# A change to a kernel

A Trainium2 kernel in raw Bass. Each change is traced through the code before it is run; then its result is given, and at the end why.

## The inputs

From the reference program:

~~~python
kernel_name = 'mk_adj_ffn_d1_adj_r2_e8e964'
~~~

The reference program's inputs, by name, type and shape:

~~~text
x: float32 [32, 256, 128]
adj: float32 [32, 256, 256]
nodemask: float32 [32, 256]
L0_gnn_W: float32 [128, 128]
L0_gnn_b: float32 [128]
L0_gnn_a1: float32 [128]
L0_gnn_a2: float32 [128]
L0_gnn_att_b: float32 []
L0_ffn_gate_w: float32 [128, 16]
L0_ffn_gate_b: float32 [16]
L0_ffn_w1: float32 [16, 128, 256]
L0_ffn_b1: float32 [16, 256]
L0_ffn_w2: float32 [16, 256, 128]
L0_ffn_b2: float32 [16, 128]
L0_ffn_gamma: float32 [128]
L0_ffn_beta: float32 [128]
~~~

## The kernel

This version passes the check below. Parts that the changes do not touch are left out, as marked.

~~~python
from contextlib import ExitStack
import concourse.bass as bass
from concourse import mybir
F32 = mybir.dt.float32
BF16 = mybir.dt.bfloat16
I32 = mybir.dt.int32
U32 = mybir.dt.uint32
ALU = mybir.AluOpType
ACT = mybir.ActivationFunctionType
AX = mybir.AxisListType.X
P = 128
D = 128
GRAPHS, NODES = 32, 256
TPG = NODES // P
PAIRS = GRAPHS // 2
TPP = 2 * TPG
TILES = GRAPHS * TPG
TOKENS = GRAPHS * NODES
XCHUNKS = ((0, 4), (4, 16), (16, 32), (32, 48), (48, 64))
TPX = max(hi - lo for lo, hi in XCHUNKS)
EXPERTS, HID, TOPK = 16, 256, 2
FC = HID // P
BT = 256
TPB = BT // P
IN_RING = 8
RING = 4
NBLK = -(-(TOKENS * TOPK // BT + EXPERTS) // IN_RING) * IN_RING
BTURNS = NBLK // IN_RING
CAP = TOKENS + BT
PAD_ROW = EXPERTS * CAP
TO, WEIGHT, FIRST = D, D + 1, D + 2
RW = D + 3
B1, B2 = HID + FC * D, HID + FC * D + FC
WCOLS = B2 + D
HA = D + 2
GT = 4
GROUPS = TILES // GT
CRING = 4
CTURNS = GROUPS // CRING
DVE_FROM = 3
LOOP_FROM, LOOP_TO = 4, PAIRS - 2
SCATTERS = TPP * TOPK
EPS = 1e-5
def begun(turn, ago=1):
    return not isinstance(turn, int) or turn >= ago
def valid(pair):
    return not isinstance(pair, int) or 0 <= pair < PAIRS
def build(nc, x, adj, nodemask, gnn_w, gnn_b, gnn_a1, gnn_a2, att_b, gate_w, gate_b, experts, gamma, beta, out):
    ctx = ExitStack()
    with ctx:
        def sb(name, shape, dt=F32):
            return ctx.enter_context(nc.sbuf_tensor(name, shape, dt))
        def sem(name):
            return ctx.enter_context(nc.semaphore(name))
        sorted_x = nc.dram_tensor("sorted_x", (PAD_ROW + BT, RW), F32, kind="Internal").ap()
        token_y = nc.dram_tensor("token_y", (TOKENS * TOPK, D), F32, kind="Internal").ap()
        ident = sb("ident", [P, P])
        before = sb("before", [P, P], BF16)
# ... lines 59 to 62 left out
        iota_e = sb("iota_e", [P, EXPERTS])
# ... lines 64 to 75 left out
        gate_w_sb = sb("gate_w_sb", [D, EXPERTS])
        gate_b_bc = sb("gate_b_bc", [P, EXPERTS])
        gamma_bc = sb("gamma_bc", [P, D])
        beta_bc = sb("beta_bc", [P, D])
        mask_t = sb("mask_t", [P, TILES])
        mask_sq = sb("mask_sq", [P, TILES])
        xmid = sb("xmid", [P, TILES, D])
        mv1 = sb("mv1", [P, TILES, 2])
        rs1 = sb("rs1", [P, TILES])
# ... lines 85 to 93 left out
        den = sb("den", [P, 4, 2, TPG])
        st2 = sb("st2", [P, TPP, 6])
        mv2 = sb("mv2", [P, TPP, 2])
        rs2 = sb("rs2", [P, 4, TPP])
        lead = sb("lead", [P, TPP])
        xrow = sb("xrow", [P, 2, TOPK, TPP, RW])
        xn2 = sb("xn2", [P, TPP, D])
        xn2T = sb("xn2T", [P, TPP * P])
        logits = sb("logits", [P, TPP, EXPERTS])
        m8 = sb("m8", [P, TPP, 8])
        i8 = sb("i8", [P, TPP, 8], U32)
        onehot = sb("onehot", [P, TPP, TOPK, EXPERTS])
        chosen = sb("chosen", [P, TPP, EXPERTS], BF16)
        count = sb("count", [P, EXPERTS])
        row_of = sb("row_of", [P, TPP, EXPERTS])
        picked = sb("picked", [P, TPP, TOPK, EXPERTS])
        rows = sb("rows", [P, 2, TPP, TOPK], I32)
        cnt_i = sb("cnt_i", [P, 2, EXPERTS], I32)
        nblk = sb("nblk", [P, EXPERTS])
# ... lines 113 to 123 left out
        y_row = sb("y_row", [P, RING, TPB], I32)
        got = sb("got", [P, CRING, GT, TOPK, D])
        y = sb("y", [P, CRING, GT, D])
        st3 = sb("st3", [P, CRING, GT, 6])
# ... lines 128 to 131 left out
        psum = ctx.enter_context(nc.psum_tensor("psum", [P, 8, 512], F32))
# ... lines 133 to 135 left out
        h_v = h_ps[:, 0:TPG * HA].rearrange("p (t c) -> p t c", c=HA)
        gate_v = route_ps[:, 0:TPP * EXPERTS].rearrange("p (t e) -> p t e", e=EXPERTS)
        rank_v = route_ps[:, TPP * EXPERTS:2 * TPP * EXPERTS].rearrange("p (t e) -> p t e", e=EXPERTS)
        total_v = route_ps[:, 2 * TPP * EXPERTS:(2 * TPP + 1) * EXPERTS]
        weights_in, consts_in, late_in = sem("weights_in"), sem("consts_in"), sem("late_in")
        const_done = sem("const_done")
        pool_step, dve_step = sem("pool_step"), sem("dve_step")
# ... lines 143 to 147 left out
        adjT_g, h_g, s1_done, h_sb_g, sig_g, att_g = (
            sem("adjT_g"), sem("h_g"), sem("s1_done"), sem("h_sb_g"), sem("sig_g"), sem("att_g"))
        agg_g, xmid_done = sem("agg_g"), sem("xmid_done")
        stats2, rstd2_done, xn2_done, xrow_done = sem("stats2"), sem("rstd2_done"), sem("xn2_done"), sem("xrow_done")
        x_kept = sem("x_kept")
        x2T_done, x2T_copied, gate_done = sem("x2T_done"), sem("x2T_copied"), sem("gate_done")
        chosen_done, rank_done, rows_done = sem("chosen_done"), sem("rank_done"), sem("rows_done")
        scattered = [sem(f"scattered{p}") for p in range(2)]
        fill_done, table_cols, table_ps, table_done, filled = (
# ... lines 157 to 165 left out
        res_out = [sem(f"res_out{q}") for q in range(CRING)]
        pool_passed, dve_passed, sp_passed = sem("pool_passed"), sem("dve_passed"), sem("sp_passed")
        def free_after(i, slot):
            return 16 * SCATTERS * ((i - slot) // 2)
        x_v = x.rearrange("g (t p) c -> p (g t) c", p=P)
        out_v = out.rearrange("g (t p) c -> p (g t) c", p=P)
        adj_v = adj.rearrange("g (t p) n -> g p t n", p=P)
        token_v = token_y.rearrange("(t p k) c -> p t k c", p=P, k=TOPK)
        block = ctx.enter_context(nc.Block())
        @block.sync
        def _(sp):
# ... lines 177 to 183 left out
            def load_adj(i):
                for p in range(2):
                    if begun(i):
                        sp.wait_ge(adjT_g, 2 * i + p - 1)
                    sp.dma_start(adj_in[:, p, :, :], adj_v[2 * i + p, :, :, :]).then_inc(adj_in_s[p], 16)
            load_adj(0)
            for dst, src in ((gate_w_sb[:, :], gate_w), (gate_b_bc[:, :], gate_b.partition_broadcast(P)),
                             (gamma_bc[:, :], gamma.partition_broadcast(P)),
                             (beta_bc[:, :], beta.partition_broadcast(P))):
# ... lines 193 to 198 left out
            for e in range(0, EXPERTS, 2):
                row = sp.value_load(fill_row[0:1, e:e + 1], min_val=0, max_val=PAD_ROW - BT)
                sp.dma_start(sorted_x[bass.ds(row, BT), :].rearrange("(p t) c -> p t c", t=TPB),
                             pad_rows[:, :, :]).then_inc(filled, 16)
            sp.wait_ge(table_done, 1)
            def load_block(k, q):
                b = k * IN_RING + q
                entry = sp.value_load(tab[0:1, bass.ds(b, 1)], min_val=0, max_val=PAD_ROW * EXPERTS + EXPERTS - 1)
                e = (entry & (EXPERTS - 1)).with_bounds(min_val=0, max_val=EXPERTS - 1)
                row = (entry >> (EXPERTS.bit_length() - 1)).with_bounds(min_val=0, max_val=PAD_ROW)
                if begun(k):
                    sp.wait_ge(yb_done, b - IN_RING + 1)
                    sp.sem_inc(sp_passed, 1)
                sp.dma_start(wb[:, q, :], experts[bass.ds(e, 1), :, :].rearrange("a p c -> p (a c)")
                             ).then_inc(block_in[q], 16)
                if not begun(k) and q == 0:
                    sp.wait_ge(filled, 16 * (EXPERTS + 1))
                    sp.wait_ge(scattered[0], 16 * SCATTERS * PAIRS // 2)
                    sp.wait_ge(scattered[1], 16 * SCATTERS * PAIRS // 2)
                sp.dma_start(xb[:, q, :, :], sorted_x[bass.ds(row, BT), :].rearrange("(p t) c -> p t c", t=TPB)
                             ).then_inc(block_in[q], 16)
            for q in range(IN_RING):
# ... lines 221 to 226 left out
            def load_group(k, q):
                g = k * CRING + q
                if begun(k):
                    sp.wait_ge(added, g - CRING + 1)
                sp.dma_start(got[:, q, :, :, :], token_v[:, bass.ds(g * GT, GT), :, :]).then_inc(got_in[q], 16)
            for q in range(CRING):
                load_group(0, q)
            with sp.Fori(1, CTURNS) as k:
                for q in range(CRING):
                    load_group(k, q)
            for q in range(CRING):
                sp.wait_ge(res_out[q], 16 * CTURNS)
        @block.gpsimd
        def _(pool):
            g = nc.gpsimd
            g.memset(ident[:, :], 0.0).then_inc(pool_step, 1)
            g.memset(before[:, :], 1.0).then_inc(pool_step, 1)
            g.memset(pad_rows[:, :, :], 0.0).then_inc(pool_step, 1)
            g.memset(ones[:, :], 1.0).then_inc(const_done, 1)
            g.memset(ones_f[:, :], 1.0).then_inc(const_done, 1)
            g.memset(neg_half[:, :], -0.5).then_inc(const_done, 1)
            g.memset(eps_t[:, :], EPS).then_inc(const_done, 1)
            for k in range(TOPK):
                g.memset(xrow[:, :, k, :, FIRST], 1.0 - k).then_inc(const_done, 1)
            pool.wait_ge(pool_step, 3)
            g.affine_select(out=ident[:, :], in_=ident[:, :], compare_op=ALU.not_equal, fill=1.0, base=0,
                            pattern=[[-1, P]], channel_multiplier=1).then_inc(const_done, 1)
            g.affine_select(out=before[:, :], in_=before[:, :], compare_op=ALU.is_gt, fill=0.0, base=0,
                            pattern=[[1, P]], channel_multiplier=-1).then_inc(const_done, 1)
            for dst, pattern, base, by_partition in (
                    (iota_e[:, :], [[1, EXPERTS]], 0, 0), (iota_p[:, :], [[0, 1]], 0, 1),
                    (first_row[:, :], [[CAP, EXPERTS]], 0, 0), (result_row[:, :, :], [[1, TOPK], [2 * P, TILES]], 0, 2),
                    (pad_rows[:, :, TO], [[2, TPB]], 2 * TOKENS, 2 * TPB)):
                g.iota(dst, pattern=pattern, base=base, channel_multiplier=by_partition,
                       allow_small_or_imprecise_dtypes=True).then_inc(const_done, 1)
            def rstd1_of(c):
                lo, hi = XCHUNKS[c]
                pool.wait_ge(stats1, c + 1)
                g.tensor_scalar(rs1[:, lo:hi], mv1[:, lo:hi, 1], EPS, None, ALU.add).then_inc(pool_step, 1)
                g.tensor_scalar(shift1[:, 0, lo:hi], mv1[:, lo:hi, 0], -1.0, None, ALU.mult).then_inc(pool_step, 1)
                pool.wait_ge(pool_step, 3 + 3 * c + 2)
                g.tensor_tensor(rstd1[:, lo:hi], rs1[:, lo:hi], neg_half[:, 0:hi - lo], ALU.pow).then_inc(pool_step, 1)
                pool.wait_ge(pool_step, 3 + 3 * c + 3)
                g.tensor_tensor(shift1[:, 1, lo:hi], shift1[:, 0, lo:hi], rstd1[:, lo:hi], ALU.mult
                                ).then_inc(rstd1_done, (hi - lo) // TPP)
            def rstd2(i):
                pool.wait_ge(stats2, i + 1)
                g.tensor_tensor(rs2[:, 1, :], rs2[:, 0, :], neg_half[:, 0:TPP], ALU.pow).then_inc(pool_step, 1)
                pool.wait_ge(pool_step, 3 + 3 * len(XCHUNKS) + i + 1)
                g.tensor_tensor(rs2[:, 3, :], rs2[:, 2, :], rs2[:, 1, :], ALU.mult).then_inc(rstd2_done, 1)
            def scatter(slot, tiles):
                for t in tiles:
                    for k in range(TOPK):
                        pool.indirect_dma_start(
                            sorted_x, bass.IndirectOffsetOnAxis(ap=rows[:, slot, t, k:k + 1], axis=0),
                            xrow[:, slot, k, t, :], None).then_inc(scattered[slot], 16)
            def turn(m, slot):
                if valid(m - 3):
                    pool.wait_ge(xrow_done, m - 2)
                    pool.wait_ge(rows_done, m - 2)
                    pool.sem_inc(pool_passed, 1)
                    scatter(slot, range(TPP - 1))
                if valid(m - 1):
                    rstd2(m - 1)
                if valid(m - 3):
                    scatter(slot, range(TPP - 1, TPP))
            for c in range(len(XCHUNKS)):
                rstd1_of(c)
            for m in range(1, LOOP_FROM):
                turn(m, (m - 3) % 2)
            with pool.Fori(0, (LOOP_TO - LOOP_FROM) // 2) as j:
                for s in range(2):
                    turn(LOOP_FROM + 2 * j + s, (LOOP_FROM + s - 3) % 2)
            for m in range(LOOP_TO, PAIRS + 3):
                turn(m, (m - 3) % 2)
            with pool.Fori(0, NBLK // RING) as k:
                for q in range(RING):
                    pool.wait_ge(yb_done, k * RING + q + 1)
                    pool.sem_inc(pool_passed, 1)
                    for t in range(TPB):
                        pool.indirect_dma_start(
                            token_y, bass.IndirectOffsetOnAxis(ap=y_row[:, q, t:t + 1], axis=0), yb[:, q, t, :], None,
                            bounds_check=TOKENS * TOPK - 1, oob_is_err=False).then_inc(yb_out[q], 16)
            def finish(k, q):
                i = k * CRING + q
                pool.wait_ge(z_done, i + 1)
                g.tensor_tensor(z[:, q, :, :], z[:, q, :, :], gamma_bc[:, None, :].broadcast_to([P, GT, D]), ALU.mult
                                ).then_inc(scaled, 1)
                if begun(k):
                    pool.wait_ge(res_out[q], 16 * k)
                pool.wait_ge(scaled, i + 1)
                g.tensor_tensor(res[:, q, 0:DVE_FROM, :], z[:, q, 0:DVE_FROM, :], xmid[:, bass.ds(i * GT, DVE_FROM), :],
                                ALU.add).then_inc(res_done, 1)
            for q in range(CRING):
                finish(0, q)
            with pool.Fori(1, CTURNS) as k:
                for q in range(CRING):
                    finish(k, q)
        @block.scalar
        def _(act):
            for c, (lo, hi) in enumerate(XCHUNKS):
                if c == 1:
                    act.wait_ge(weights_in, 16 * 6)
                act.dma_start(xmid[:, lo:hi, :], x_v[:, lo:hi, :]).then_inc(x_in[c], 16)
            def norm1(i):
                act.wait_ge(rstd1_done, i + 1)
                if begun(i):
                    act.wait_ge(xT_done, i)
                for t in range(TPP):
                    tile = bass.ds(i * TPP + t, 1)
                    last = act.activation(xn[:, t, :], xmid[:, tile, :].rearrange("p a c -> p (a c)"), ACT.Identity,
                                          bias=shift1[:, 1, tile], scale=rstd1[:, tile])
                last.then_inc(xn_done, 1)
            def transposed2(i):
                act.wait_ge(x2T_done, i + 1)
                if begun(i):
                    act.wait_ge(gate_done, i)
                act.copy(xn2T[:, :], xT_ps).then_inc(x2T_copied, 1)
            def keep(i, slot):
                if begun(i, 2):
                    act.wait_ge(scattered[slot], free_after(i, slot))
                act.copy(xrow[:, slot, :, :, TO], result_row[:, :, bass.ds(i * TPP, TPP)])
                act.copy(xrow[:, slot, :, :, 0:D], xn2[:, None, :, :].broadcast_to([P, TOPK, TPP, D])).then_inc(x_kept, 1)
            def weigh(i, slot):
                act.wait_ge(chosen_done, i + 1)
                for k in range(TOPK):
                    last = act.activation(xrow[:, slot, k, :, WEIGHT], lead[:, :], ACT.Sigmoid, scale=1.0 - 2.0 * k)
                last.then_inc(xrow_done, 1)
            def transposed(i):
                act.wait_ge(xT_done, i + 1)
                if begun(i):
                    act.wait_ge(h_g, 2 * i)
                act.copy(xnT[:, :], xT_ps).then_inc(xT_copied, 1)
            def keep_h(i, p, slot):
                act.wait_ge(h_g, 2 * i + p + 1)
                if begun(i, 2):
                    act.wait_ge(agg_g, 2 * i + p - 3)
                act.copy(h_sb[:, slot, p, :, :], h_v).then_inc(h_sb_g, 1)
            def sigmoids(i, slot):
                act.wait_ge(s1_done, i + 1)
                for p in range(2):
                    act.wait_ge(h_sb_g, 2 * i + p + 1)
                    if begun(i):
                        act.wait_ge(att_g, 2 * i + p - 1)
                    for t in range(TPG):
                        last = act.activation(sig[:, p, t, :], s1_ps[:, p * NODES:(p + 1) * NODES], ACT.Sigmoid,
                                              bias=h_sb[:, slot, p, t, HA - 1:HA])
                    last.then_inc(sig_g, 1)
            def norm2(i):
                act.wait_ge(rstd2_done, i + 1)
                if begun(i):
                    act.wait_ge(x2T_done, i)
                    act.wait_ge(x_kept, i)
                for t in range(TPP):
                    last = act.activation(xn2[:, t, :], xmid[:, bass.ds(i * TPP + t, 1), :].rearrange("p a c -> p (a c)"),
                                          ACT.Identity, bias=rs2[:, 3, t:t + 1], scale=rs2[:, 1, t:t + 1])
                last.then_inc(xn2_done, 1)
            def turn(m, slot):
                if valid(m - 2):
                    transposed2(m - 2)
                if valid(m + 1):
                    keep_h(m + 1, 0, 1 - slot)
                if valid(m + 2):
                    norm1(m + 2)
                if valid(m + 1):
                    keep_h(m + 1, 1, 1 - slot)
                    sigmoids(m + 1, 1 - slot)
                if valid(m - 2):
                    keep(m - 2, slot)
                if valid(m + 2):
                    transposed(m + 2)
                if valid(m - 2):
                    weigh(m - 2, slot)
                if valid(m - 1):
                    norm2(m - 1)
            act.wait_ge(const_done, 13)
# ... lines 403 to 412 left out
            for e in range(1, EXPERTS, 2):
                row = act.value_load(fill_row[0:1, e:e + 1], min_val=0, max_val=PAD_ROW - BT)
                act.dma_start(sorted_x[bass.ds(row, BT), :].rearrange("(p t) c -> p t c", t=TPB),
                              pad_rows[:, :, :]).then_inc(filled, 16)
            def relu(k, q):
                b = k * IN_RING + q
                act.wait_ge(l1_done, b + 1)
                if begun(k) or q >= RING:
                    act.wait_ge(l2_done, b - RING + 1)
                for c in range(FC):
                    last = act.activation(hid[:, q % RING, c, :], psum[:, 2 + q % 2, c * BT:(c + 1) * BT], ACT.Relu,
                                          bias=wb[:, q, B1 + c:B1 + c + 1])
                last.then_inc(hid_done, 1)
                if begun(k) or q >= RING:
                    act.wait_ge(yb_done, b - RING + 1)
                for t in range(TPB):
# ... lines 429 to 436 left out
            def deviation(k, q):
                act.wait_ge(y_done, k * CRING + q + 1)
                act.activation(rs3[:, q, 0, :], mv3[:, q, :, 1], ACT.Sqrt, bias=eps_t[:, :]).then_inc(std_done, 1)
            def normalise(k, q):
                g = k * CRING + q
                act.wait_ge(shift_done, g + 1)
                if begun(k):
                    act.wait_ge(res_done, g - CRING + 1)
                    act.wait_ge(dve_added, g - CRING + 1)
                for t in range(GT):
                    last = act.activation(z[:, q, t, :], y[:, q, t, :], ACT.Identity, bias=rs3[:, q, 2, t:t + 1],
                                          scale=rs3[:, q, 1, t:t + 1])
                last.then_inc(z_done, 1)
            def store_group(k, q):
                g = k * CRING + q
                act.wait_ge(res_done, g + 1)
                act.wait_ge(dve_added, g + 1)
                act.dma_start(out_v[:, bass.ds(g * GT, GT), :], res[:, q, :, :]).then_inc(res_out[q], 16)
            for q in range(CRING):
                deviation(0, q)
                normalise(0, q)
            store_group(0, 0)
            with act.Fori(1, CTURNS) as k:
                for q in range(CRING):
                    deviation(k, q)
                    normalise(k, q)
                    if q < CRING - 1:
                        store_group(k - 1, q + 1)
                    else:
                        store_group(k, 0)
            for q in range(1, CRING):
                store_group(CTURNS - 1, q)
        @block.vector
        def _(dve):
            v = nc.vector
            steps = [0]
            def step(instruction):
                instruction.then_inc(dve_step, 1)
                steps[0] = steps[0] + 1
                return steps[0]
            def setup():
                dve.wait_ge(weights_in, 16 * 6)
                v.tensor_copy(a1_bc[:, :], vec[:, 0:1].broadcast_to([P, P])).then_inc(setup_dve, 1)
                v.tensor_tensor(vec[:, 3:4], vec[:, 0:1], vec[:, 1:2], ALU.add).then_inc(setup_dve, 1)
                v.memset(h_bias[:, D:D + 1], 1.0).then_inc(setup_dve, 1)
                v.memset(w_aug[:, D:D + 1], 0.0).then_inc(setup_dve, 1)
# ... lines 483 to 488 left out
                v.tensor_copy(u1_bc[:, :], psum[:, 0, 2 * P:3 * P]).then_inc(setup_dve, 1)
                v.tensor_tensor(h_bias[:, D + 1:D + 2], psum[0:1, 0, P + 1:P + 2], att_b_sb[:, :], ALU.add
                                ).then_inc(setup_dve, 1)
                dve.wait_ge(dve_step, n)
                step(v.tensor_tensor(mask_sq[:, :], mask_t[:, :], mask_t[:, :], ALU.mult))
            def stats_of(c):
                lo, hi = XCHUNKS[c]
                dve.wait_ge(x_in[c], 16)
                if c:
                    dve.wait_ge(stats1, c)
                for t in range(lo, hi):
                    n = step(v.bn_stats(st1[:, t - lo, :], xmid[:, t, :]))
                dve.wait_ge(dve_step, n)
                for t in range(lo, hi):
                    last = v.bn_aggr(mv1[:, t, :], st1[:, t - lo, :])
                last.then_inc(stats1, 1)
            def attend(i, p, t):
                if t == 0:
                    dve.wait_ge(adjT_g, 2 * i + p + 1)
                    dve.wait_ge(sig_g, 2 * i + p + 1)
                    if begun(i):
                        dve.wait_ge(agg_g, 2 * i + p - 1)
                last = v.scalar_tensor_tensor(
                    out=att[:, p, t, :], in0=adjT_ps[:, p, t * NODES:(t + 1) * NODES],
                    scalar=mask_t[:, bass.ds((2 * i + p) * TPG + t, 1)], in1=sig[:, p, t, :], op0=ALU.mult, op1=ALU.mult)
                if t == TPG - 1:
                    last.then_inc(att_g, 1)
            def by_graph(cols, i):
                return cols[:, bass.ds(i * TPP, TPP)].rearrange("p (g t) -> p g t", t=TPG)
            def attention_and_residual(m):
                i, res, now = m - 1, valid(m - 1), valid(m)
                if res:
                    dve.wait_ge(agg_g, 2 * i + 2)
                    n = step(v.tensor_tensor(den[:, 0, :, :], agg_v[:, :, :, D], by_graph(mask_t, i), ALU.mult))
                if now:
                    attend(m, 0, 0)
                if res:
                    dve.wait_ge(dve_step, n)
                    n = step(v.tensor_scalar(den[:, 1, :, :], den[:, 0, :, :], 1e-8, None, ALU.add))
                if now:
                    attend(m, 0, 1)
                if res:
                    dve.wait_ge(dve_step, n)
                    n = step(v.reciprocal(den[:, 2, :, :], den[:, 1, :, :]))
                if now:
                    attend(m, 1, 0)
                if res:
                    dve.wait_ge(dve_step, n)
                    n = step(v.tensor_tensor(den[:, 3, :, :], den[:, 2, :, :], by_graph(mask_sq, i), ALU.mult))
                if now:
                    attend(m, 1, 1)
                if res:
                    dve.wait_ge(dve_step, n)
                    for t in range(TPP):
                        row = xmid[:, bass.ds(i * TPP + t, 1), :].rearrange("p a c -> p (a c)")
                        ins = v.scalar_tensor_tensor(out=row, in0=agg_v[:, t // TPG, t % TPG, 0:D],
                                                     scalar=den[:, 3, t // TPG, t % TPG:t % TPG + 1],
                                                     in1=row, op0=ALU.mult, op1=ALU.add)
                    ins.then_inc(xmid_done, 1)
            def variance_and_route(m):
                i, var, now = m - 1, valid(m - 1), valid(m - 2)
                if var:
                    dve.wait_ge(xmid_done, i + 1)
                    dve.sem_inc(dve_passed, 1)
                    for t in range(TPP):
                        n = step(v.bn_stats(st2[:, t, :], xmid[:, bass.ds(i * TPP + t, 1), :].rearrange("p a c -> p (a c)")))
                if now:
                    dve.wait_ge(gate_done, m - 1)
                    n = step(v.tensor_tensor(logits[:, :, :], gate_v, gate_b_bc[:, None, :].broadcast_to([P, TPP, EXPERTS]),
                                             ALU.add))
                if now:
                    dve.wait_ge(dve_step, n)
                    dve.sem_inc(dve_passed, 1)
                    for t in range(TPP):
                        n = step(v.max(m8[:, t, :], logits[:, t, :]))
                if var:
                    dve.wait_ge(dve_step, n - TPP if now else n)
                    dve.sem_inc(dve_passed, 1)
                    for t in range(TPP):
                        n = step(v.bn_aggr(mv2[:, t, :], st2[:, t, :]))
                if now:
                    dve.wait_ge(dve_step, n - TPP if var else n)
                    dve.sem_inc(dve_passed, 1)
                    for t in range(TPP):
                        n = step(v.max_index(i8[:, t, :], m8[:, t, :], logits[:, t, :]))
                    if begun(m - 2):
                        dve.wait_ge(xrow_done, m - 2)
                    v.tensor_tensor(lead[:, :], m8[:, :, 0], m8[:, :, 1], ALU.subtract)
                if var:
                    dve.wait_ge(dve_step, n - TPP if now else n)
                    v.tensor_scalar(rs2[:, 2, :], mv2[:, :, 0], -1.0, None, ALU.mult)
                    v.tensor_scalar(rs2[:, 0, :], mv2[:, :, 1], EPS, None, ALU.add).then_inc(stats2, 1)
                if now:
                    dve.wait_ge(dve_step, n)
                    n = step(v.tensor_tensor(
                        onehot[:, :, :, :],
                        i8[:, :, 0:TOPK].rearrange("p t (k a) -> p t k a", a=1).broadcast_to([P, TPP, TOPK, EXPERTS]),
                        iota_e[:, None, None, :].broadcast_to([P, TPP, TOPK, EXPERTS]), ALU.is_equal))
                    dve.wait_ge(dve_step, n)
                    v.tensor_tensor(chosen[:, :, :], onehot[:, :, 0, :], onehot[:, :, 1, :], ALU.add).then_inc(chosen_done, 1)
            def place(i, slot):
                dve.wait_ge(rank_done, i + 1)
                n = step(v.tensor_tensor(row_of[:, :, :], rank_v, count[:, None, :].broadcast_to([P, TPP, EXPERTS]), ALU.add))
                dve.wait_ge(dve_step, n)
                step(v.tensor_tensor(count[:, :], count[:, :], total_v, ALU.add))
                n = step(v.tensor_tensor(picked[:, :, :, :], onehot[:, :, :, :],
                                         row_of[:, :, None, :].broadcast_to([P, TPP, TOPK, EXPERTS]), ALU.mult))
                if begun(i, 2):
                    dve.wait_ge(scattered[slot], free_after(i, slot))
                dve.wait_ge(dve_step, n)
                with nc.allow_low_precision(reason="whole numbers below 2**24 are summed in float32, then stored as int32"):
                    v.tensor_reduce(rows[:, slot, :, :], picked[:, :, :, :], axis=AX, op=ALU.add).then_inc(rows_done, 1)
            def turn(m, slot):
                attention_and_residual(m)
                variance_and_route(m)
                if valid(m - 2):
                    place(m - 2, slot)
            stats_of(0)
            setup()
            for c in range(1, len(XCHUNKS) - 1):
                stats_of(c)
            turn(0, 0)
            stats_of(len(XCHUNKS) - 1)
            turn(1, 1)
            per = steps[0]
            turn(2, 0)
            per = steps[0] - per
            turn(3, 1)
            base = steps[0]
            with dve.Fori(0, (LOOP_TO - LOOP_FROM) // 2) as j:
                for s in range(2):
                    steps[0] = base + j * (2 * per) + s * per
                    turn(LOOP_FROM + 2 * j + s, (LOOP_FROM + s) % 2)
            steps[0] = base + per * (LOOP_TO - LOOP_FROM)
            for m in range(LOOP_TO, PAIRS + 2):
                turn(m, m % 2)
            dve.wait_ge(dve_step, steps[0])
            v.tensor_copy(fill_row[:, :], count[:, :]).then_inc(fill_done, 1)
            n = step(v.scalar_tensor_tensor(out=past[:, 0, :], in0=count[:, :], scalar=float(BT - 1), in1=first_row[:, :],
                                            op0=ALU.add, op1=ALU.subtract))
            dve.wait_ge(dve_step, n)
            n = step(v.tensor_copy(cnt_i[:, 0, :], past[:, 0, :]))
            dve.wait_ge(dve_step, n)
            n = step(v.tensor_scalar(cnt_i[:, 1, :], cnt_i[:, 0, :], BT.bit_length() - 1, None, ALU.arith_shift_right))
            dve.wait_ge(dve_step, n)
            n = step(v.tensor_copy(nblk[:, :], cnt_i[:, 1, :]))
            dve.wait_ge(dve_step, n)
            n = step(v.tensor_tensor_scan(last_blk[:, :], ones_f[:, 0:EXPERTS], nblk[:, :], 0.0, ALU.mult, ALU.add))
            dve.wait_ge(dve_step, n)
            n = step(v.tensor_scalar(past[:, 0, :], last_blk[:, :], iota_p[:, :], None, ALU.is_le))
            dve.wait_ge(dve_step, n)
            step(v.tensor_reduce(blk[:, 0:1], past[:, 0, :], axis=AX, op=ALU.add))
            n = step(v.tensor_tensor(past[:, 1, :], past[:, 0, :], nblk[:, :], ALU.mult))
            dve.wait_ge(dve_step, n)
            n = step(v.tensor_reduce(blk[:, 1:2], past[:, 1, :], axis=AX, op=ALU.add))
            dve.wait_ge(dve_step, n)
            step(v.tensor_scalar(blk[:, 3:4], blk[:, 0:1], float(EXPERTS - 1), None, ALU.min))
            step(v.tensor_scalar(blk[:, 4:5], blk[:, 0:1], float(EXPERTS), None, ALU.is_lt))
            n = step(v.tensor_tensor(blk[:, 2:3], iota_p[:, :], blk[:, 1:2], ALU.subtract))
            dve.wait_ge(dve_step, n)
            n = step(v.scalar_tensor_tensor(out=blk[:, 5:6], in0=blk[:, 2:3], scalar=float(BT), in1=blk[:, 4:5],
                                            op0=ALU.mult, op1=ALU.mult))
            dve.wait_ge(dve_step, n)
            n = step(v.scalar_tensor_tensor(out=blk[:, 6:7], in0=blk[:, 0:1], scalar=float(CAP), in1=blk[:, 5:6],
                                            op0=ALU.mult, op1=ALU.add))
            dve.wait_ge(dve_step, n)
            v.scalar_tensor_tensor(out=blk[:, 7:8], in0=blk[:, 6:7], scalar=float(EXPERTS), in1=blk[:, 3:4],
                                   op0=ALU.mult, op1=ALU.add).then_inc(table_cols, 1)
            dve.wait_ge(table_ps, 1)
            v.tensor_copy(tab[:, :], psum[0:1, 0, 0:P]).then_inc(table_done, 1)
            def block_x(k, q):
                b, h = k * IN_RING + q, q % RING
                dve.wait_ge(xbT_ps_done, b + 1)
                if begun(k) or q >= RING:
                    dve.wait_ge(l1_done, b - RING + 1)
                v.tensor_copy(xbT[:, h, :], psum[:, q % 2, 0:BT]).then_inc(xbT_done, 1)
            def block_y(b, q, earlier):
                h = q % RING
                if begun(earlier):
                    dve.wait_ge(yb_out[h], 16 * TPB * earlier)
                dve.wait_ge(l2_done, b + 1)
                n = step(v.tensor_tensor(
                    yb[:, h, :, :], psum[:, 4 + q % 2, 0:TPB * D].rearrange("p (t c) -> p t c", c=D),
                    wb[:, q, None, B2:B2 + D].broadcast_to([P, TPB, D]), ALU.add))
                v.tensor_copy(y_row[:, h, :], xb[:, q, :, TO])
                dve.wait_ge(first_done, b + 1)
                dve.wait_ge(dve_step, n)
                for t in range(TPB):
                    last = v.scalar_tensor_tensor(out=yb[:, h, t, :], in0=yb[:, h, t, :],
                                                  scalar=xb[:, q, t, WEIGHT:WEIGHT + 1],
                                                  in1=x_first[:, h, t, :], op0=ALU.mult, op1=ALU.add)
                last.then_inc(yb_done, 1)
            def add_beta(k):
                tiles = xmid[:, bass.ds(k * GT, GT), :]
                v.tensor_tensor(tiles, tiles, beta_bc[:, None, :].broadcast_to([P, GT, D]), ALU.add)
            base = steps[0]
            def turn_b(k, q):
                block_x(k, q)
                b = k * IN_RING + q - 2
                steps[0] = base + b
                block_y(b, (q - 2) % IN_RING, k * (IN_RING // RING) + (q - 2) // RING)
# ... lines 690 to 702 left out
            for b in (NBLK - 2, NBLK - 1):
                block_y(b, b % IN_RING, b // RING)
            def add(k, q):
                dve.wait_ge(got_in[q], 16 * (k + 1))
                if begun(k):
                    dve.wait_ge(z_done, k * CRING + q - CRING + 1)
                v.tensor_tensor(y[:, q, :, :], got[:, q, :, 0, :], got[:, q, :, 1, :], ALU.add).then_inc(added, 1)
            def aggregate(q):
                for t in range(GT):
                    last = v.bn_aggr(mv3[:, q, t, :], st3[:, q, t, :])
                last.then_inc(y_done, 1)
            def stats(k, q):
                dve.wait_ge(added, k * CRING + q + 1)
                dve.sem_inc(dve_passed, 1)
                for t in range(GT):
                    step(v.bn_stats(st3[:, q, t, :], y[:, q, t, :]))
            def shift(g, q):
                dve.wait_ge(std_done, g + 1)
                n = step(v.reciprocal(rs3[:, q, 1, :], rs3[:, q, 0, :]))
                dve.wait_ge(dve_step, n)
                v.scalar_tensor_tensor(out=rs3[:, q, 2, :], in0=mv3[:, q, :, 0], scalar=-1.0, in1=rs3[:, q, 1, :],
                                       op0=ALU.mult, op1=ALU.mult).then_inc(shift_done, 1)
            def finish(k, q):
                g = k * CRING + q
                dve.wait_ge(scaled, g + 1)
                if begun(k):
                    dve.wait_ge(res_out[q], 16 * k)
                v.tensor_tensor(res[:, q, DVE_FROM:GT, :], z[:, q, DVE_FROM:GT, :],
                                xmid[:, bass.ds(g * GT + DVE_FROM, GT - DVE_FROM), :], ALU.add).then_inc(dve_added, 1)
            def turn_c(k, q):
                last_q = (q - 1) % CRING
                n = steps[0]
                add(k, q)
                dve.wait_ge(dve_step, n)
                dve.sem_inc(dve_passed, 1)
                aggregate(last_q)
                stats(k, q)
                shift(k * CRING + q - 1, last_q)
            add(0, 0)
            stats(0, 0)
            for q in range(1, CRING):
# ... lines 744 to 746 left out
            with dve.Fori(1, CTURNS) as k:
                for q in range(CRING):
                    steps[0] = base + ((k - 1) * CRING + q) * per
                    turn_c(k, q)
                    if q < CRING - 1:
                        finish(k - 1, q + 1)
                    else:
                        finish(k, 0)
            dve.wait_ge(dve_step, base + (GROUPS - CRING) * per)
# ... lines 756 to 761 left out
        def _(pe):
# ... lines 763 to 772 left out
            def transpose_x(i):
                pe.wait_ge(xn_done, i + 1)
                if begun(i, 4):
                    pe.wait_ge(x2T_copied, i - 3)
                for t in range(TPP):
                    last = tr(xT_ps[:, t * P:(t + 1) * P], xn[:, t, :], ident[:, :])
                last.then_inc(xT_done, 1)
            def transpose_adj(i):
                for p in range(2):
                    pe.wait_ge(adj_in_s[p], 16 * (i + 1))
                    if begun(i):
                        pe.wait_ge(att_g, 2 * i + p - 1)
                    for jt in range(TPG):
                        for it in range(TPG):
                            last = tr(adjT_ps[:, p, jt * NODES + it * P:jt * NODES + (it + 1) * P],
                                      adj_in[:, p, it, jt * P:(jt + 1) * P], ident[:, :])
                    last.then_inc(adjT_g, 1)
            def project(i):
                pe.wait_ge(xT_copied, i + 1)
                for p in range(2):
                    if begun(i) or p:
                        pe.wait_ge(h_sb_g, 2 * i + p)
                    for t in range(TPG):
# ... lines 796 to 798 left out
                    if p == 0:
                        last.then_inc(h_g, 1)
                        if begun(i):
                            pe.wait_ge(sig_g, 2 * i)
                        mm(s1_ps, u1_bc[:, :], xnT[:, :], start=True, stop=True).then_inc(s1_done, 1)
                last.then_inc(h_g, 1)
            def aggregate(i, slot):
                if begun(i):
                    pe.wait_ge(xmid_done, i)
                for p in range(2):
                    pe.wait_ge(h_sb_g, 2 * i + p + 1)
                    pe.wait_ge(att_g, 2 * i + p + 1)
                    for it in range(TPG):
                        for jt in range(TPG):
                            last = mm(agg_v[:, p, it, :], att[:, p, jt, it * P:(it + 1) * P], h_sb[:, slot, p, jt, 0:D + 1],
                                      start=(jt == 0), stop=(jt == TPG - 1))
                    last.then_inc(agg_g, 1)
            def transpose_x2(i, fronts):
                pe.wait_ge(xn2_done, i + 1)
                pe.wait_ge(xT_copied, fronts)
                for t in range(TPP):
                    last = tr(xT_ps[:, t * P:(t + 1) * P], xn2[:, t, :], ident[:, :])
                last.then_inc(x2T_done, 1)
            def gate(i):
                if not begun(i):
                    pe.wait_ge(late_in, 16 * 4)
                pe.wait_ge(x2T_copied, i + 1)
                if begun(i):
                    pe.wait_ge(rows_done, i)
                for t in range(TPP):
                    last = mm(gate_v[:, t, :], xn2T[:, t * P:(t + 1) * P], gate_w_sb[:, :], start=True, stop=True)
                last.then_inc(gate_done, 1)
            def rank(i):
                pe.wait_ge(chosen_done, i + 1)
                for t in range(TPP):
                    for s in range(t):
                        mm(rank_v[:, t, :], ones[:, :], chosen[:, s, :], start=(s == 0), stop=False)
                    mm(rank_v[:, t, :], before[:, :], chosen[:, t, :], start=(t == 0), stop=True)
                for t in range(TPP):
                    last = mm(total_v, ones[:, :], chosen[:, t, :], start=(t == 0), stop=(t == TPP - 1))
                last.then_inc(rank_done, 1)
            def turn(m, slot):
                if valid(m - 2):
                    transpose_x2(m - 2, m + 2 if not isinstance(m, int) else min(m + 2, PAIRS))
                if valid(m + 1):
                    project(m + 1)
                if valid(m - 2):
                    gate(m - 2)
                if valid(m):
                    aggregate(m, slot)
                if valid(m - 2):
                    rank(m - 2)
                if valid(m + 2):
                    transpose_x(m + 2)
                if valid(m + 1):
                    transpose_adj(m + 1)
# ... lines 855 to 865 left out
            def turn_x(k, q, early):
                pe.wait_ge(block_in[q], 32 * (k + 1))
                if not early:
                    pe.wait_ge(xbT_done, k * IN_RING + q - 1)
                for t in range(TPB):
                    last = tr(psum[:, q % 2, t * P:(t + 1) * P], xb[:, q, t, 0:D], ident[:, :])
                last.then_inc(xbT_ps_done, 1)
            def layer1(b, q, early):
                pe.wait_ge(xbT_done, b + 1)
                if not early:
                    pe.wait_ge(hid_done, b - 1)
                for c in range(FC):
                    last = mm(psum[:, 2 + q % 2, c * BT:(c + 1) * BT], wb[:, q, c * P:(c + 1) * P], xbT[:, q % RING, :],
                              start=True, stop=True)
                last.then_inc(l1_done, 1)
            def layer2(b, q, early):
                pe.wait_ge(hid_done, b + 1)
                if not early:
                    pe.wait_ge(yb_done, b - 1)
                for t in range(TPB):
                    for c in range(FC):
                        last = mm(psum[:, 4 + q % 2, t * D:(t + 1) * D], hid[:, q % RING, c, t * P:(t + 1) * P],
                                  wb[:, q, HID + c * D:HID + (c + 1) * D], start=(c == 0), stop=(c == FC - 1))
                last.then_inc(l2_done, 1)
# ... lines 890 to 904 left out
def kernel(x, adj, nodemask, L0_gnn_W, L0_gnn_b, L0_gnn_a1, L0_gnn_a2, L0_gnn_att_b, L0_ffn_gate_w, L0_ffn_gate_b,
# ... lines 906 to 923 left out
    args = [nc.dram_tensor(name, a.shape, F32, kind="ExternalInput").ap() for name, a in arrays.items()]
    out = nc.dram_tensor("out_dram", (GRAPHS, NODES, D), F32, kind="ExternalOutput").ap()
# ... lines 926 to 928 left out
~~~

## The check

Each version is built for the chip and then run in the instruction-level simulator with its race detector on. The run must end, and the outputs must be finite and agree with the reference within bounds. A version can fail by a data race, a semaphore race, a deadlock, NaN or inf, wrong values, a read of memory that it has not written, or a refusal by the build. The simulator fills memory that was never written with NaN and refuses most reads of bytes that still belong to an earlier tile. The race detector takes semaphore waits and drains, with what follows from them, as order. Queue order serves between TensorE's matmuls and transposes, except in the row-tile case below; on another engine it does not order a compute instruction's write after an earlier compute instruction's read, whatever the distance. It also counts as data races, when nothing orders them, two engines on one PSUM bank and 32-partition quadrant, reads included; two matmuls from different row tiles of one tiling mode into one bank and quadrant; and two Pool instructions in which different Q7 cores both read or both write the same 16 partitions, the cores being counted from each operand's start partition. A wait on an engine's compute instruction covers its earlier compute instructions. Most reads of SBUF or PSUM bytes last written under another tensor's name are refused, padding included.

## Change 1, to the kernel above

~~~diff
--- before.py
+++ after.py
@@ -270,6 +270,8 @@
                 g.tensor_tensor(shift1[:, 1, lo:hi], shift1[:, 0, lo:hi], rstd1[:, lo:hi], ALU.mult
                                 ).then_inc(rstd1_done, (hi - lo) // TPP)
             def rstd2(i):
+                if begun(i):
+                    pool.wait_ge(xn2_done, i)
                 pool.wait_ge(stats2, i + 1)
                 g.tensor_tensor(rs2[:, 1, :], rs2[:, 0, :], neg_half[:, 0:TPP], ALU.pow).then_inc(pool_step, 1)
                 pool.wait_ge(pool_step, 3 + 3 * len(XCHUNKS) + i + 1)
@@ -545,47 +547,42 @@
                                                      scalar=den[:, 3, t // TPG, t % TPG:t % TPG + 1],
                                                      in1=row, op0=ALU.mult, op1=ALU.add)
                     ins.then_inc(xmid_done, 1)
-            def variance_and_route(m):
-                i, var, now = m - 1, valid(m - 1), valid(m - 2)
-                if var:
-                    dve.wait_ge(xmid_done, i + 1)
-                    dve.sem_inc(dve_passed, 1)
-                    for t in range(TPP):
-                        n = step(v.bn_stats(st2[:, t, :], xmid[:, bass.ds(i * TPP + t, 1), :].rearrange("p a c -> p (a c)")))
-                if now:
-                    dve.wait_ge(gate_done, m - 1)
-                    n = step(v.tensor_tensor(logits[:, :, :], gate_v, gate_b_bc[:, None, :].broadcast_to([P, TPP, EXPERTS]),
-                                             ALU.add))
-                if now:
-                    dve.wait_ge(dve_step, n)
-                    dve.sem_inc(dve_passed, 1)
-                    for t in range(TPP):
-                        n = step(v.max(m8[:, t, :], logits[:, t, :]))
-                if var:
-                    dve.wait_ge(dve_step, n - TPP if now else n)
-                    dve.sem_inc(dve_passed, 1)
-                    for t in range(TPP):
-                        n = step(v.bn_aggr(mv2[:, t, :], st2[:, t, :]))
-                if now:
-                    dve.wait_ge(dve_step, n - TPP if var else n)
-                    dve.sem_inc(dve_passed, 1)
-                    for t in range(TPP):
-                        n = step(v.max_index(i8[:, t, :], m8[:, t, :], logits[:, t, :]))
-                    if begun(m - 2):
-                        dve.wait_ge(xrow_done, m - 2)
-                    v.tensor_tensor(lead[:, :], m8[:, :, 0], m8[:, :, 1], ALU.subtract)
-                if var:
-                    dve.wait_ge(dve_step, n - TPP if now else n)
-                    v.tensor_scalar(rs2[:, 2, :], mv2[:, :, 0], -1.0, None, ALU.mult)
-                    v.tensor_scalar(rs2[:, 0, :], mv2[:, :, 1], EPS, None, ALU.add).then_inc(stats2, 1)
-                if now:
-                    dve.wait_ge(dve_step, n)
-                    n = step(v.tensor_tensor(
-                        onehot[:, :, :, :],
-                        i8[:, :, 0:TOPK].rearrange("p t (k a) -> p t k a", a=1).broadcast_to([P, TPP, TOPK, EXPERTS]),
-                        iota_e[:, None, None, :].broadcast_to([P, TPP, TOPK, EXPERTS]), ALU.is_equal))
-                    dve.wait_ge(dve_step, n)
-                    v.tensor_tensor(chosen[:, :, :], onehot[:, :, 0, :], onehot[:, :, 1, :], ALU.add).then_inc(chosen_done, 1)
+            def variance(i):
+                dve.wait_ge(xmid_done, i + 1)
+                dve.sem_inc(dve_passed, 1)
+                for t in range(TPP):
+                    n = step(v.bn_stats(st2[:, t, :], xmid[:, bass.ds(i * TPP + t, 1), :].rearrange("p a c -> p (a c)")))
+                dve.wait_ge(dve_step, n)
+                dve.sem_inc(dve_passed, 1)
+                for t in range(TPP):
+                    n = step(v.bn_aggr(mv2[:, t, :], st2[:, t, :]))
+                dve.wait_ge(dve_step, n)
+                if begun(i):
+                    dve.wait_ge(rstd2_done, i)
+                v.tensor_scalar(rs2[:, 2, :], mv2[:, :, 0], -1.0, None, ALU.mult)
+                v.tensor_scalar(rs2[:, 0, :], mv2[:, :, 1], EPS, None, ALU.add).then_inc(stats2, 1)
+            def route(i):
+                dve.wait_ge(gate_done, i + 1)
+                n = step(v.tensor_tensor(logits[:, :, :], gate_v, gate_b_bc[:, None, :].broadcast_to([P, TPP, EXPERTS]),
+                                         ALU.add))
+                dve.wait_ge(dve_step, n)
+                dve.sem_inc(dve_passed, 1)
+                for t in range(TPP):
+                    n = step(v.max(m8[:, t, :], logits[:, t, :]))
+                dve.wait_ge(dve_step, n)
+                dve.sem_inc(dve_passed, 1)
+                for t in range(TPP):
+                    n = step(v.max_index(i8[:, t, :], m8[:, t, :], logits[:, t, :]))
+                if begun(i):
+                    dve.wait_ge(xrow_done, i)
+                v.tensor_tensor(lead[:, :], m8[:, :, 0], m8[:, :, 1], ALU.subtract)
+                dve.wait_ge(dve_step, n)
+                n = step(v.tensor_tensor(
+                    onehot[:, :, :, :],
+                    i8[:, :, 0:TOPK].rearrange("p t (k a) -> p t k a", a=1).broadcast_to([P, TPP, TOPK, EXPERTS]),
+                    iota_e[:, None, None, :].broadcast_to([P, TPP, TOPK, EXPERTS]), ALU.is_equal))
+                dve.wait_ge(dve_step, n)
+                v.tensor_tensor(chosen[:, :, :], onehot[:, :, 0, :], onehot[:, :, 1, :], ALU.add).then_inc(chosen_done, 1)
             def place(i, slot):
                 dve.wait_ge(rank_done, i + 1)
                 n = step(v.tensor_tensor(row_of[:, :, :], rank_v, count[:, None, :].broadcast_to([P, TPP, EXPERTS]), ALU.add))
@@ -600,7 +597,10 @@
                     v.tensor_reduce(rows[:, slot, :, :], picked[:, :, :, :], axis=AX, op=ALU.add).then_inc(rows_done, 1)
             def turn(m, slot):
                 attention_and_residual(m)
-                variance_and_route(m)
+                if valid(m - 1):
+                    variance(m - 1)
+                if valid(m - 2):
+                    route(m - 2)
                 if valid(m - 2):
                     place(m - 2, slot)
             stats_of(0)
~~~

### Trace

Step 1. The hunks in order.
- Hunk 1: `rstd2(i)` on Pool gains `pool.wait_ge(xn2_done, i)` when `begun(i)`. It touches semaphore xn2_done and, behind it, rs2 columns 1 and 3.
- Hunk 2: `variance_and_route(m)` becomes `variance(i)` and `route(i)` on Vector. Buffers: st2, mv2, rs2, logits, m8, i8, lead, onehot, chosen. The new wait is `dve.wait_ge(rstd2_done, i)`. The `n - TPP` waits become plain `n` waits.
- Hunk 3: `turn` calls variance(m-1), then route(m-2), then place(m-2). No shape, bank or slot changes.

Step 2. Step counts. The loop relies on `per`, measured over turn 2. Old turn with both halves: 4 bn_stats, 1 logits, 4 max, 4 bn_aggr, 4 max_index, 1 onehot = 18. New: variance 8, route 1+4+4+1 = 10, total 18. Turn 2 has both halves (variance(1), route(0)), and so do turns 3 to 15. The lead, rs2 and chosen instructions are unstepped in both forms. `per` and `base` therefore still match the loop, and `steps[0] = base + per * (LOOP_TO - LOOP_FROM)` is right for LOOP_FROM=4, LOOP_TO=14.

Step 3. Removed ordering. Formerly the rs2 writes for pair i came after `dve.wait_ge(gate_done, m - 1)`, that is gate_done >= i. gate(i-1) waits x2T_copied >= i, which waits x2T_done, then xn2_done >= i, then rstd2_done >= i. So that one wait ordered the rs2 writes of Vector and Pool after the previous readers. Now variance comes before it, and each dependency needs its own closure.

Step 4. rs2 columns 0 and 2: does Vector overwrite them while Pool still reads pair i-1? Readers are the pow (column 0) and the final multiply (columns 2 and 1), the latter with `.then_inc(rstd2_done, 1)`. Vector waits rstd2_done >= i. For i=1 that is 1, met by rstd2(0); for i=8 it is 8, met by rstd2(7); for i=15 it is 15. The pow lies earlier on Pool and is also waited for through pool_step. At i=0 there is no earlier reader. Both columns are written after the wait, column 2 included. Ordered.

Step 5. rs2 columns 1 and 3: Pool writes them, Scalar norm2(i-1) reads them as scale and bias. `pool.wait_ge(xn2_done, i)` stands before the pow, and norm2(i-1) increments xn2_done at its last activation. For i=1 the value 1 is norm2(0); i=15 needs 15. Pool's own earlier read of column 1 in the multiply of i-1 is covered too: norm2(i-1) waited rstd2_done >= i. Column 1 is read by the new multiply only after the pool_step wait, whose constant 3+15+i+1 is untouched since no Pool step was added.

Step 6. Within Vector, queue order does not order a write after a read. st2: bn_stats(i) overwrites what bn_aggr(i-1) read, and the prior variance ended with `dve.wait_ge(dve_step, n)` on that bn_aggr. mv2: bn_aggr(i) overwrites what the two unstepped tensor_scalar of i-1 read. Is anything later waited on? In every turn with variance(m-1), `res` is also true, and attention_and_residual issues the stepped den multiply after them and waits for it; a wait on an instruction covers earlier ones. That holds for turn 2 (variance(0) to variance(1), with no route in turn 1) up to turn 16. Reads after writes: bn_aggr after the wait on bn_stats, tensor_scalar after the wait on bn_aggr. Both hold.

Step 7. route. logits: add, wait n, max, wait n, max_index, wait n. The next add comes after that last wait, so the reads of logits are done. m8 is read by max_index and by the unstepped lead subtract; the onehot step follows it and is waited on, which covers it before the next max. m8 is ready for lead through the wait after max. i8 is read by onehot, which is waited on before chosen. lead's reader, weigh(i-1), is covered by `dve.wait_ge(xrow_done, i)`, the same value as the old m-2. chosen is overwritten after rank(i-1) read it: place(i-1) waited rank_done >= i. onehot is overwritten after picked and chosen of i-1: place waited on picked, which is later than chosen.

Step 8. PSUM. variance reads no PSUM. route reads gate_v after gate_done >= i+1; rank on TensorE writes the same region group only after chosen_done >= i+1, whose increment follows the logits add on Vector. The next gate waits rows_done >= i. `place` is unchanged. The assignment of some banks is in left-out lines, but no PSUM access changes its partners.

Step 9. Since stats2 no longer implies gate_done, do consumers downstream of stats2 lose order? norm2(i) writes xn2: it waits x2T_done >= i and x_kept >= i itself. transpose_x2(i) writes xT_ps: it waits xT_copied >= fronts. At the tail, fronts stays 16; at m=15, transpose_x2(13) must follow transposed2(12). It waits xn2_done >= 14, set by norm2(13) in Scalar turn 14, after transposed2(12) in that turn. At m=16 the same holds with 15 and transposed2(13). xn2T is guarded by `act.wait_ge(gate_done, i)`. xmid's residual write is of another pair. Beyond `rs2`, nothing leaned on the lost edge.

Step 10. Could the two new waits close a cycle? Vector turn m waits rstd2_done >= m-1, from rstd2(m-2) in Pool turn m-1. That needs xrow_done and rows_done m-3 (Scalar and Vector turns m-2), xn2_done m-2 (norm2(m-3), Scalar turn m-2) and stats2 m-1 (Vector turn m-1). All are earlier turns. Scalar turn m-2 needs chosen_done m-3 from Vector turn m-2, att_g from attend(m-2) in Vector turn m-2, and keep(m-4) needs the scatters of pair m-6, all issued in Pool turn m-3. Pool turn m waits xn2_done >= m-1, from norm2(m-2) in Scalar turn m-1; before it, keep(m-3) needs scatters of m-5, fully issued in Pool turn m-2, including the tile held until after rstd2. weigh(m-3) needs chosen_done m-2 from Vector turn m-1, whose variance(m-2) needs rstd2_done m-2 from Pool turn m-2. Each chain descends.

Step 11. Ends. Turn 0: neither half. Turn 1: variance(0), no new wait. Turn 2 on Pool: xn2_done >= 1 from norm2(0), in Scalar turn 1, which needs norm1(3) and so rstd1_done 4; Pool finished all chunks before its turns. Turn 16: variance(15), route(14). Turn 17: route(15) alone. On Pool, turn 16 runs rstd2(15) waiting xn2_done 15, set in Scalar turn 15; turns 17 and 18 scatter only.

Step 12. Semaphores. In the printed lines, xn2_done is incremented only by Scalar and rstd2_done only by Pool, each in one ordered stream, with no clears shown. The waits take loop expressions of the same form as existing ones. `begun` returns true for expressions, and i >= 1 holds inside both loops. No operand is new, so no legality question arises; the arithmetic is identical.

Step 13. Weighing. No fault was found. The riskiest new access is Pool's earlier overwrite of rs2 columns 1 and 3 against norm2(i-1), closed by `pool.wait_ge(xn2_done, i)`; its twin on Vector is closed by `dve.wait_ge(rstd2_done, i)`. What remains is risk in left-out lines. The forecast is that the version passes.

Verdict before the run: it passes the check (chance of passing: 93 in 100).

### Result

The version passed the check.

## Why change 1 passed

A near version failed with a data race:

~~~text
RaceCondition: Single-core race (core 0)
WRITE(rs2) without proper synchronization with prior op READ(rs2) which is Activation instruction #44, but this WRITE is only synchronized with Activation instructions through #42.
Prior Instruction I-1270 : ACT Activation wait:S[rstd2_done]>=1 out=[dt.float32@xn2_set:[[512, 128], [1, 128]]] in=[dt.float32@xmid_set:[[8192, 128], [1, 128]], dt.float32@rs2_set+12:[[16, 128], [1, 1]], dt.float32@rs2_set+4:[[16, 128], [1, 1]], 0] func=ActivationFunctionType.Identity 
[cut]
~~~

From that version to this one:

~~~diff
--- before.py
+++ after.py
@@ -271,4 +271,6 @@
                                 ).then_inc(rstd1_done, (hi - lo) // TPP)
             def rstd2(i):
+                if begun(i):
+                    pool.wait_ge(xn2_done, i)
                 pool.wait_ge(stats2, i + 1)
                 g.tensor_tensor(rs2[:, 1, :], rs2[:, 0, :], neg_half[:, 0:TPP], ALU.pow).then_inc(pool_step, 1)
~~~

The easiest place to break is `rs2`. In the kernel before the change, Vector issued the `rs2` writes of pair i only after `dve.wait_ge(gate_done, m - 1)`, so `stats2` implied gate_done >= i. Through gate, transpose_x2 and norm2 that implied xn2_done >= i. `variance(i)` now runs ahead of `route`, so `stats2` no longer says that norm2(i-1) has finished reading columns 1 and 3.

The near version lacks `pool.wait_ge(xn2_done, i)` in `rstd2`, and it failed. The prior read I-1270 waits rstd2_done >= 1 and reads rs2 at +12 and +4. With TPP = 4 these are `rs2[:, 3, 0:1]` and `rs2[:, 1, 0:1]` in norm2(0). The cut message does not name the write. It is likely the pair 1 pow into `rs2[:, 1, :]`, since Vector writes only columns 0 and 2. The write was ordered with Activation only through #42, while the read is #44.

The added wait at i = 1 needs norm2(0)'s last activation, which covers its earlier ones. Vector's writes of columns 0 and 2 are held by `dve.wait_ge(rstd2_done, i)`. Every new wait looks to an earlier turn, so no cycle forms. The deciding rule, from the check and the message, is that an overwrite must be ordered after another engine's read, by semaphore waits or drains and what follows from them.

On a chip. No chip run of this version is shown, and a pass in the simulator leaves that open.

The trace in hindsight. The forecast was right. Step 3 decided it by finding that one `gate_done` wait had carried the protection of `rs2`. Step 5 closed columns 1 and 3 with the same line whose absence made the near version fail, and step 4 closed columns 0 and 2. Recounted, the step totals (8 + 10 = 18), the values at i = 1 and 15, and the turn chains of step 10 agree with the code. No step's conclusion is false, but the index in step 8 is loose: after route(i) the next gate is gate(i+1), which waits rows_done >= i+1. The pass settles, for the simulator, the deadlock question of steps 10 and 11 and the lost-edge question of step 9. Step 8 rested partly on bank assignments in left-out lines, and step 12 spoke only for the printed increments.

To carry over. When a fused engine routine is split so that one half no longer follows a wait of the other, list every buffer which that wait protected transitively, including those written by a third engine downstream. Then check that each overwrite is still ordered after the last reader, by its own wait or by one that implies it.
